# A change to a kernel

A Trainium2 kernel in raw Bass. Each change is traced through the code before it is run; then its result is given, and at the end why.

## The inputs

From the reference program:

~~~python
kernel_name = 'mk_adj_preln_d4_adj_r2_af1c97'
~~~

The reference program's inputs, by name, type and shape:

~~~text
x: float32 [1354, 256]
adj: float32 [1354, 1354]
L0_gnn_weight: float32 [256, 256]
L0_gnn_learnable_diag_1: float32 [256]
L0_gnn_bias: float32 [256]
L1_gnn_W_sa: float32 [256, 256]
L1_gnn_a_sa: float32 [1, 512]
L1_gnn_W_gcnb: float32 [256, 256]
L1_gnn_b_gcnb: float32 [256]
L1_gnn_Wa: float32 [1, 512]
L1_gnn_ba: float32 [1]
L1_gnn_Wb: float32 [1, 512]
L1_gnn_bb: float32 [1]
L2_gnn_W_stack: float32 [2, 256, 512]
L3_gnn_W1: float32 [256, 64]
L3_gnn_W2: float32 [64, 64]
L3_gnn_W3: float32 [256, 64]
L3_gnn_U1: float32 [2, 256, 256]
L3_gnn_U2: float32 [2, 256, 256]
L3_gnn_U3: float32 [2, 256, 256]
L3_gnn_gamma: float32 [256]
L3_gnn_beta: float32 [256]
~~~

## The kernel

This version passes the check below. Parts that the changes do not touch are left out, as marked.

~~~python
from contextlib import ExitStack
import concourse.bass as bass
from concourse import mybir
F32 = mybir.dt.float32
F32R = mybir.dt.float32r
U32 = mybir.dt.uint32
ALU = mybir.AluOpType
ACT = mybir.ActivationFunctionType
AX = mybir.AxisListType
P = 128
N = 1354
NT = -(-N // P)
NP = NT * P
D = 256
KB = D // P
BANK = 512
CHUNKS = [(c, min(BANK, N - c)) for c in range(0, N, BANK)]
# ... lines 18 to 21 left out
PIECES = [(0, 4), (4, 8), (8, NT)]
BASE_BITS = 0x38000000
TOP_BIT = 26
# ... lines 25 to 30 stand in the diff
STR = {name: NT * k for k, name in enumerate(["L2a", "L2b", "A0", "A1"])}
GAL1A = [GA["L1b"] + 2 * t + 2 for t in range(NT)]
GAL1B = [GA["L1b"] + 2 * t + 1 for t in range(NT)]
SCO = {name: NT * k for k, name in enumerate(["L2a", "L2b", "A0", "A1"])}
MSK = {name: NT * k for k, name in enumerate(["L1a", "L2a", "L2b"])}
KEEP = {name: NT * k for k, name in enumerate(["A0", "A1"])}
WPREP = {name: k + 1 for k, name in enumerate(["L0", "L1", "L1r", "L2a", "L2b", "L3q", "L3a"])}
NORM = {name: k + 1 for k, name in enumerate(["L0", "L1", "L2", "L3", "end"])}
def wait(eng, sem, value):
    if isinstance(value, int) and value <= 0:
        return
    eng.wait_ge(sem, value)
def pipeline(eng, *steps, peel=3, first=0, ring=2):
    def turn(t, place, static):
        for lag, step in steps:
            if static and not 0 <= t - lag < NT:
                continue
            step(t - lag, (place - lag) % ring)
    for t in range(first, peel):
        turn(t, t % ring, True)
    if peel < NT:
        assert (NT - peel) % ring == 0
        with eng.Fori(peel, NT - ring + 1, ring) as t:
            for k in range(ring):
                turn(t + k, (peel + k) % ring, False)
    for t in range(NT, NT + max(lag for lag, _ in steps)):
        turn(t, t % ring, True)
# ... lines 58 to 65 left out
def build(nc, x, adjT, w0, d0, b0, w_sa, a_sa, w_gc, b_gc, wa, ba, wb, bb, w_l2, w1, w2, w3, u1, u2, u3, gamma,
          beta, out):
    with ExitStack() as ctx:
        def sb(name, shape, dt=F32, at=ctx):
            return at.enter_context(nc.sbuf_tensor(name, shape, dt))
        def sem(name):
            return ctx.enter_context(nc.semaphore(name))
        X = sb("x_rows", [P, NT, D])
# ... lines 74 to 78 left out
        with ExitStack() as whole:
            FG = sb("feat_fb", [P, NT, 2 * D], F32, whole)
# ... lines 81 to 83 left out
        with ExitStack() as whole:
            L1S = sb("e_strip", [P, 2, NP], F32, whole)
            ADJ = sb("adj_strip", [P, 2, NT, P], F32, whole)
        with ExitStack() as whole:
            UT = sb("u_turned_fb", [P, 2, 4 * KB, P], F32, whole)
        SH = sb("strip_hi_buf", [P, 2, NT, P], F32R)
        SL = sb("strip_lo_buf", [P, 2, NT, P], F32R)
        TMP = sb("tmp", [P, NP])
        with ExitStack() as whole:
            UW = sb("u_weights", [P, KB, 4 * D], F32, whole)
        WH = sb("w_hi_buf", [P, KB, 520], F32R)
        WL = sb("w_lo_buf", [P, KB, 520], F32R)
# ... lines 96 to 102 stand in the diff
        var = sb("var_eps", [P, NT])
        std = sb("std", [P, NT])
# ... lines 105 to 108 left out
        cut, mass, bits, cand, keep, zkept, rkept, target = (small[:, 7 + k, :] for k in range(8))
        den, rden, ra = (small[:, 15 + k, :] for k in range(3))
        nudged, relu_sum, sign_sum, upper, below, above, strict, ties, qlim, short, over, acc, open_, tied, bad = (
# ... lines 112 to 115 left out
        flags = sb("flags", [P, 3])
        real = sb("real_row", [P, 1])
        flag_i = sb("flag_int", [1, 3], U32)
# ... lines 119 to 126 left out
        strip = TMP[:, :].rearrange("p (j i) -> p j i", j=NT)
# ... lines 128 to 146 left out
        with ExitStack() as scope:
            E = sb("e_rows", [P, NT, N], F32, scope)
# ... lines 149 to 151 left out
            with ExitStack() as s5:
                EQ = sb("is_tie", [P, NT, N], mybir.dt.uint8, s5)
# ... lines 154 to 164 left out
        kept_t = [TMP[:, :], ET2[:, :]]
        SC = ctx.enter_context(nc.psum_tensor("scores", [P, 3 * BANK], F32))
        TP = ctx.enter_context(nc.psum_tensor("turned_ps", [P, 3 * BANK], F32))
# ... lines 168 to 184 left out
        projected = sem("projected")
        proj_hi, proj_read = sem("proj_hi"), sem("proj_read")
        strip_hi, strip_lo = sem("strip_hi"), sem("strip_lo")
        gathered, gather_read = sem("gathered"), sem("gather_read")
# ... lines 189 to 193 left out
        ld_u, ld_strip = sem("ld_u"), [sem(f"ld_strip_{b}") for b in range(2)]
        s_gathered, s_scaled, y_from_h = sem("s_gathered"), sem("s_scaled"), sem("y_from_h")
        t_gathered, t_scaled, t_turned, t_copied, t_product, t_done, flag_read = (sem(n) for n in (
            "t_gathered", "t_scaled", "t_turned", "t_copied", "t_product", "t_done", "flag_read"))
        cand_ready, act_step = sem("cand_ready"), sem("act_step")
        flag_ready, flag_sum = sem("flag_ready"), sem("flag_sum")
        general = {name: sem(f"general_{name}") for name in KEEP}
# ... lines 201 to 209 left out
        def w_rows(w):
            return w.rearrange("(k p) n -> p k n", p=P)
        def jrows(tile):
            return tile[:, 0:NP].rearrange("p (j i) -> p j i", j=NT)
# ... lines 214 to 223 left out
            return [(c, n, pbank[r // 2][1 + k][:, 0:2 * n].rearrange("p (k i) -> p k i", k=2),
                     slice(2 * k, 2 * k + 2)) for k in range(banks if n else 0)]
# ... lines 226 to 232 stand in the diff
        t_z, flag_out = TP[:, 2 * BANK:2 * BANK + D], TP[0:1, 2 * BANK + D:2 * BANK + D + 3]
        def cols(t):
            return bass.ds(t * P, P)
        @block.sync
        def _(sp):
            for k, (t0, t1) in enumerate(PIECES):
                sp.dma_start(X[:, t0:t1, :],
                             x[t0 * P:t1 * P, :].rearrange("(t p) d -> p t d", p=P)).then_inc(ld_x[k], 16)
            sp.dma_start(d1[:, :], d0.rearrange("(k p) -> p k", p=P), allow_slow_non_contiguous=True).then_inc(ld_small, 16)
            sp.dma_start(bcast[:, :], b0.rearrange("(a n) -> a n", a=1).broadcast_to([P, D])).then_inc(ld_small, 16)
            sp.dma_start(raw[:, :, 0:D], w_rows(w0)).then_inc(ld_w, 16)
            for t in range(NT):
                sp.dma_start(AT[:, t, :], adjT[t * P:(t + 1) * P, :]).then_inc(ld_adj, 16)
            sp.dma_start(abc[:, :], a_sa.broadcast_to([P, 2 * D])).then_inc(ld_l1, 16)
            sp.dma_start(bgc[:, :], b_gc.rearrange("(a n) -> a n", a=1).broadcast_to([P, D])).then_inc(ld_l1, 16)
            sp.dma_start(bab[:, 0:1], ba.rearrange("(a n) -> a n", a=1).broadcast_to([P, 1])).then_inc(ld_l1, 16)
            sp.dma_start(bab[:, 1:2], bb.rearrange("(a n) -> a n", a=1).broadcast_to([P, 1])).then_inc(ld_l1, 16)
            sp.wait_ge(turned, PJ["L0"] + NT)
            sp.dma_start(raw[:, :, 0:D], w_rows(w_gc)).then_inc(ld_w, 16)
            sp.dma_start(raw[:, :, D + 6:D + 6 + D], w_rows(w_sa)).then_inc(ld_w, 16)
            for c, (w, half) in enumerate([(wa, 0), (wb, 0), (wa, 1), (wb, 1)]):
                sp.dma_start(raw[:, :, D + c:D + c + 1],
                             w[0:1, half * D:(half + 1) * D].rearrange("a (k p) -> p k a", p=P),
                             allow_slow_non_contiguous=True).then_inc(ld_w, 16)
            sp.wait_ge(turned, PJ["L1"] + NT)
            sp.dma_start(raw[:, :, 0:64], w_rows(w1)).then_inc(ld_w, 16)
            sp.dma_start(raw[0:64, 0, 64:128], w2).then_inc(ld_w, 16)
            sp.wait_ge(w12_m, 1)
            sp.dma_start(raw[:, :, 0:2 * D], w_rows(w_l2[0])).then_inc(ld_w, 16)
            sp.wait_ge(strip_lo, STR["L2a"] + NT)
            sp.wait_ge(strip_hi, STR["L2a"] + NT)
            sp.dma_start(raw[:, :, 0:2 * D], w_rows(w_l2[1])).then_inc(ld_w, 16)
            sp.wait_ge(strip_lo, STR["L2b"] + NT)
            sp.wait_ge(strip_hi, STR["L2b"] + NT)
            sp.dma_start(raw[:, :, 128:192], w_rows(w3)).then_inc(ld_w, 16)
# ... lines 268 to 288 stand in the diff
                sp.dma_start(out[t0 * P:full * P, :].rearrange("(t p) d -> p t d", p=P),
                             Y[:, t0:full, :]).then_inc(stored, 16)
            sp.dma_start(out[full * P:N, :], Y[0:N - full * P, full, :]).then_inc(stored, 16)
            sp.wait_ge(stored, 16 * (len(PIECES) + 1))
        LD = {}
        n = 0
        for name, count in (("L0", 1), ("L1", 6), ("L1r", 2), ("L2a", 1), ("L2b", 1), ("L3q", 1), ("L3a", 2)):
# ... lines 296 to 298 left out
        def _(pool):
            pool.memset(ident[:, :], 0.0).then_inc(consts, 1)
            pool.memset(onezero[:, :, :], 0.0).then_inc(consts, 1)
# ... lines 302 to 304 left out
            pool.memset(onezero[:, :, 0:1], 1.0).then_inc(consts, 1)
            pool.memset(same_tile[:, :, 1:9], 1.0).then_inc(consts, 1)
# ... lines 307 to 319 stand in the diff
                    pool.tensor_copy(dst_hi(b), src_hi[:, 0:kb, cols(t)])
                    pool.tensor_copy(dst_lo(b), src_lo[:, 0:kb, cols(t)]).then_inc(q_staged, 1)
                return step
            def q_l2(s0):
                return stage_q(s0, KB, TH, TL, lambda b: QH[:, b, :, :], lambda b: QL[:, b, :, :])
            def q_a(s0):
                return stage_q(s0, 1, TQH, TQL, lambda b: AQH[:, b:b + 1, :], lambda b: AQL[:, b:b + 1, :])
# ... lines 327 to 333 stand in the diff
                pipeline(pool, (0, q_a(SCO[name])))
                if name == "A0":
                    pool.wait_ge(h_rows, 2 * NT)
                    pool.tensor_copy(Y[:, :, :], H[:, :, :]).then_inc(y_from_h, 1)
                    pool.wait_ge(ld_late, 32)
                    pool.tensor_tensor(X[:, :, :], X[:, :, :], bet[:, :].rearrange("p (a d) -> p a d", a=1).broadcast_to(
                        [P, NT, D]), ALU.add).then_inc(x_beta, 1)
        @block.scalar
        def _(act):
            def split_w(name, dst, src):
                act.wait_ge(raw_ready, WPREP[name])
                act.activation(dst, src, ACT.Copy).then_inc(w_hi, 1)
# ... lines 346 to 350 left out
                def step(t, r):
                    wait(act, turned, p0 + t - 3)
                    act.activation(rows_in[:, r:r + 1, :], X[:, bass.ds(t, 1), :], ACT.Relu,
                                   bias=nmr[:, bass.ds(t, 1)], scale=rstd[:, bass.ds(t, 1)]).then_inc(staged, 1)
                return step
            def stage_copy(p0, src):
                def step(t, r):
                    wait(act, turned, p0 + t - 3)
                    act.activation(rows_in[:, r:r + 1, :], src[:, bass.ds(t, 1), :], ACT.Copy).then_inc(staged, 1)
                return step
            def turn(p0):
                def step(t, r):
                    wait(act, turned, p0 + t + 1)
                    wait(act, projected, p0 + t - 2 - r % 2)
                    act.activation(hT_H[:, :, r, :], turned_bank(r % 2), ACT.Copy).then_inc(turn_hi, 1)
                return step
            def evac(p0, *parts):
                def step(t, r):
                    wait(act, projected, p0 + t + 1)
                    ins = None
                    for part in parts:
                        done = part(t, r)
                        ins = ins if done is None else done
                    ins.then_inc(proj_hi, 1)
# ... lines 375 to 392 left out
                def step(t, b):
                    wait(act, masked, MSK[name] + t + 1)
                    wait(act, gathered, GA[name] + t - 1)
                    act.activation(SH[:, b, :, :], jrows(src[b]), ACT.Copy).then_inc(strip_hi, 1)
                return step
            def exp_l2(s0):
                def step(t, b):
                    wait(act, maxed, s0 + t + 1)
                    wait(act, strip_turned, s0 + t - 1)
                    act.activation(expt[b][:, 0:N], SC[:, 0:N], ACT.Exp, bias=nmax[:, bass.ds(t, 1)],
                                   accum_out=zsum[:, bass.ds(t, 1)]).then_inc(exped, 1)
# ... lines 404 to 466 left out
            act.wait_ge(gathered, GA["L2b"] + NT)
            act.wait_ge(gather_read, GA["L2b"] + NT)
# ... lines 469 to 474 left out
            def exp_a(s0):
                def step(t, b):
                    wait(act, maxed, s0 + t + 1)
                    act.activation(E[:, bass.ds(t, 1), :], [SC, TP][b][:, 0:N], ACT.Exp, bias=nmax[:, bass.ds(t, 1)],
                                   accum_out=zsum[:, bass.ds(t, 1)]).then_inc(exped, 1)
                return step
            def coarse(name):
                out2 = UA[:, :, :].rearrange("p t d -> p (t d)")
                before = COARSE_BITS["A0"] if name == "A1" else 0
                with act.Fori(0, COARSE_BITS[name], 1) as i:
                    act.wait_ge(cand_ready, i + (before + 1))
                    for k in range(2 * ACT_TILES):
# ... lines 487 to 489 left out
                        act.activation(out2[:, (k % 2) * N:(k % 2 + 1) * N], E[:, t, :],
                                       [ACT.Relu, ACT.Sign][k % 2], bias=nudged[:, t:t + 1],
                                       accum_out=[relu_sum, sign_sum][k % 2][:, t:t + 1]).then_inc(act_step, 1)
            def strip_of_turned(name):
                def step(t, b):
                    wait(act, strip_turned, SCO[name] + t + 1)
                    wait(act, gathered, GA[name] + t - 1)
                    act.activation(ADJ[:, b, :, :], turned_a[b], ACT.Copy).then_inc(strip_hi, 1)
                return step
            def scale_s(t):
                act.wait_ge(s_gathered, min(t + 2 - t % 2, NT))
                act.activation(FG[:, t, 0:D], s_half(t), ACT.Copy, scale=rrow[:, t:t + 1])
                act.activation(FG[:, t, D:2 * D], s_half(t), ACT.Copy, scale=rcol[:, t:t + 1]).then_inc(s_scaled, 1)
            def scale_t(t):
                act.wait_ge(t_gathered, t + 1)
                if t >= 2:
                    act.wait_ge(t_turned, t - 1)
                act.activation(UR[:, t % 2, 0:D], t_bank(t)[:, 0:D], ACT.Copy, scale=rrow[:, t:t + 1])
                act.activation(UR[:, t % 2, D:2 * D], t_bank(t)[:, D:2 * D], ACT.Copy,
                               scale=rcol[:, t:t + 1]).then_inc(t_scaled, 1)
            def copy_t(t):
                act.wait_ge(t_turned, t + 1)
                if t >= 2:
                    act.wait_ge(t_product, t - 1)
                for b in range(2):
                    ins = act.activation(UT[:, t % 2, 2 * KB * b:2 * KB * (b + 1), :],
                                         OUT[b][:, :].rearrange("p (k i) -> p k i", k=2 * KB), ACT.Copy)
                ins.then_inc(t_copied, 1)
# ... lines 518 to 527 stand in the diff
            act.wait_ge(gather_read, GA["A0"] + NT)
            act.wait_ge(w_lo, WPREP["L3a"])
            project_rows(
                PJ["L3a"], stage_copy(PJ["L3a"], UA), copy_part(lambda t: H[:, bass.ds(t, 1), :], 0, D, D),
# ... lines 532 to 543 stand in the diff
            act.activation(std[:, :], var[:, :], ACT.Sqrt).then_inc(std_ready, 1)
            act.wait_ge(norm_ready, NORM["end"])
# ... lines 546 to 550 left out
        def _(pe):
            def turn(p0):
                def step(t, r):
                    b = r % 2
                    wait(pe, staged, p0 + t + 1)
                    wait(pe, turn_hi, p0 + t - 1)
                    wait(pe, turn_lo, p0 + t - 1)
                    for k in range(KB):
                        ins = pe.transpose(TP[:, BANK * b + k * P:BANK * b + (k + 1) * P],
                                           rows_in[:, r, k * P:(k + 1) * P], ident[:, :])
                    ins.then_inc(turned, 1)
# ... lines 562 to 584 left out
            def project(p0, body):
                def step(t, r):
                    wait(pe, turn_lo, p0 + t + 1)
                    wait(pe, turn_hi, p0 + t + 1)
                    body(t, r).then_inc(projected, 1)
# ... lines 590 to 600 left out
                def step(t, b):
                    wait(pe, strip_hi, STR[name] + t + 1)
                    wait(pe, strip_lo, STR[name] + t + 1)
                    wait(pe, gather_read, GA[name] + t - 1)
                    for c0, fh, fl, n in groups:
                        for m, (left, right) in enumerate([(SH, fh), (SL, fh), (SH, fl)]):
                            for j in range(NT):
                                ins = pe.matmul(OUT[b][:, c0:c0 + n], left[:, b, j, :], right[:, j, 0:n],
                                                start=(m == 0 and j == 0), stop=(m == 2 and j == NT - 1))
                    ins.then_inc(gathered, 1)
# ... lines 611 to 632 left out
                def step(t, b):
                    wait(pe, strip_hi, STR[name] + t + 1)
                    wait(pe, gather_read, GA[name] + t - 1)
                    for j in range(NT):
                        ins = pe.matmul(OUT[b][:, 0:D], ADJ[:, b, j, :], H[:, j, :], start=(j == 0), stop=(j == NT - 1))
                    ins.then_inc(gathered, 1)
                return step
            def scores_l2(s0):
                def step(t, b):
                    wait(pe, q_staged, s0 + t + 1)
                    wait(pe, exped, s0 + t)
                    for c, n in CHUNKS:
                        for m, (q, k2) in enumerate([(QH, TH), (QL, TH), (QH, TL)]):
                            for k in range(KB):
                                ins = pe.matmul(SC[:, c:c + n], q[:, b, k, :], k2[:, KB + k, c:c + n],
                                                start=(m == 0 and k == 0), stop=(m == 2 and k == KB - 1))
                    ins.then_inc(scored, 1)
                return step
            def turn_l2(s0, m0):
                def step(t, b):
                    wait(pe, exped, s0 + t + 1)
                    wait(pe, masked, m0 + t)
                    for j in range(NT):
                        ins = pe.transpose(TP[:, j * P:(j + 1) * P], expt[b][:, j * P:(j + 1) * P], ident[:, :])
                    ins.then_inc(strip_turned, 1)
                return step
            def scores_a(s0):
                def step(t, b):
                    wait(pe, q_staged, s0 + t + 1)
                    wait(pe, exped, s0 + t - 1)
                    for c, n in CHUNKS:
                        for m, (q, k2) in enumerate([(AQH, TQH), (AQL, TQH), (AQH, TQL)]):
                            ins = pe.matmul([SC, TP][b][:, c:c + n], q[:, b, :], k2[:, 1, c:c + n], start=(m == 0),
                                            stop=(m == 2))
                    ins.then_inc(scored, 1)
                return step
            def turn_a(name):
                def step(t, b):
                    wait(pe, kept, KEEP[name] + t + 1)
                    wait(pe, strip_hi, STR[name] + t - 1)
                    for j in range(NT):
                        ins = pe.transpose(turned_a[b][:, j, :], kept_t[b][:, j * P:(j + 1) * P], ident[:, :])
                    ins.then_inc(strip_turned, 1)
# ... lines 676 to 688 left out
            pe.wait_ge(gather_read, GA["L0"] + NT)
# ... lines 690 to 718 left out
            for name in ("L2a", "L2b"):
                pe.wait_ge(w_lo, WPREP[name])
                pe.wait_ge(w12_d, 1)
                pe.wait_ge(gather_read, GA[name])
                pe.wait_ge(masked, MSK[name])
                if name != "L2a":
                    pe.wait_ge(exped, SCO[name])
# ... lines 726 to 728 left out
                pipeline(pe, (0, scores_l2(SCO[name])), (1, turn_l2(SCO[name], MSK[name])), (2, gather(name, one)))
            def gather_s(t):
                pe.wait_ge(ld_strip[t % 2], 16 * (t // 2 + 1))
                for j in range(NT):
# ... lines 733 to 743 stand in the diff
                if t >= 1:
                    pe.wait_ge(t_copied, t)
                for b, rows in enumerate([FG[:, t, :], UR[:, t % 2, :]]):
                    for k in range(2 * KB):
                        ins = pe.transpose(OUT[b][:, k * P:(k + 1) * P], rows[:, k * P:(k + 1) * P], ident[:, :])
                ins.then_inc(t_turned, 1)
            def project_t(t):
                pe.wait_ge(t_copied, t + 1)
                if t >= 1:
                    pe.wait_ge(t_done, t)
                for c in range(4):
                    for k in range(KB):
                        pe.matmul(t_z, UT[:, t % 2, KB * c + k, :], UW[:, k, c * D:(c + 1) * D],
# ... lines 757 to 765 stand in the diff
                blocks_read(PJ["L3a"], t, r)
                turned_blocks(t, r, VQH, VQL, 2)
# ... lines 768 to 774 left out
            for name, pj in (("A0", "L3q"), ("A1", "L3a")):
                pe.wait_ge(proj_read, PJ[pj] + NT)
                pe.wait_ge(proj_hi, PJ[pj] + NT)
                pipeline(pe, (0, scores_a(SCO[name])))
                pe.wait_ge(exped, SCO[name] + NT)
                if name == "A0":
                    pe.wait_ge(h_rows, 2 * NT)
# ... lines 782 to 801 stand in the diff
                    raised(name, 1)
                pipeline(pe, (0, turn_a(name)), (1, gather_whole(name)))
                if name == "A0":
                    pe.wait_ge(w_lo, WPREP["L3a"])
                    pe.wait_ge(gather_read, GA["A0"] + NT)
                    project_rows(PJ["L3a"], proj_l3a)
        @block.vector
        def _(dve):
            seq = [0]
            def then(ins):
                seq[0] += 1
                ins.then_inc(dve_seq, 1)
                dve.wait_ge(dve_seq, seq[0])
            base = {}
            def chain(s, per_tile):
# ... lines 817 to 824 left out
            def norm_stats(name):
# ... lines 826 to 831 left out
                dve.scalar_tensor_tensor(out=nmr[:, :], in0=mv[:, :, 0], scalar=-1.0, in1=rstd[:, :], op0=ALU.mult,
                                         op1=ALU.mult).then_inc(norm_ready, 1)
            def split_w(name, dst, src, hi):
                dve.wait_ge(w_hi, WPREP[name])
                dve.tensor_tensor(dst, src, hi.bitcast(F32), ALU.subtract).then_inc(w_lo, 1)
            def turn(p0):
                def step(t, r):
                    wait(dve, turn_hi, p0 + t + 1)
                    wait(dve, projected, p0 + t - 2 - r % 2)
                    dve.tensor_tensor(hT_L[:, :, r, :], turned_bank(r % 2), hT_H[:, :, r, :].bitcast(F32),
                                      ALU.subtract).then_inc(turn_lo, 1)
                return step
            tick_at = [-1]
            def tick():
                tick_at[0] += 1
                return dve.memset(ticks[:, tick_at[0]:tick_at[0] + 1], 0.0)
            def mark(s):
                tick().then_inc(s, 1)
            def evac(p0, body):
                def step(t, r):
                    wait(dve, projected, p0 + t + 1)
                    wait(dve, proj_hi, p0 + t + 1)
                    body(t, r).then_inc(proj_read, 1)
# ... lines 855 to 862 left out
            def lo(dst, src, hi):
                return dve.tensor_tensor(dst, src, hi.bitcast(F32), ALU.subtract)
            def read(g0, body):
                def step(t, b):
                    wait(dve, gathered, g0 + t + 1)
                    body(t, b).then_inc(gather_read, 1)
                return step
# ... lines 870 to 945 left out
            def read_l1a(t):
# ... lines 947 to 954 left out
                dve.scalar_tensor_tensor(out=U1B[:, t, :], in0=OUT[1][:, 0:D], scalar=ra[:, t:t + 1],
                                         in1=U1B[:, t, :], op0=ALU.mult, op1=ALU.add).then_inc(gather_read, 1)
            def add_piece(k):
                t0, t1 = PIECES[k]
# ... lines 959 to 986 left out
            for name in ("L2a", "L2b"):
                last = name == "L2b"
                if last:
                    dve.wait_ge(gather_read, GA["L2a"] + NT)
                    dve.wait_ge(ld_w, LD["L2b"])
                    mark(raw_ready)
                    split_w("L2b", WL[:, :, 0:2 * D], raw[:, :, 0:2 * D], WH[:, :, 0:2 * D])
                def evac_l2(t, r):
                    ins = lo(row(FL, t), pbank[r % 2][0][:, 0:D], row(FH, t))
# ... lines 996 to 998 left out
                def top(t, b):
                    wait(dve, scored, SCO[name] + t + 1)
                    dve.tensor_reduce(one(nmax, t), SC[:, 0:N], AX.X, ALU.max, negate=True).then_inc(maxed, 1)
                def mask(t, b):
                    wait(dve, strip_turned, SCO[name] + t + 1)
# ... lines 1004 to 1009 stand in the diff
                    link2(t, 1, dve.reciprocal(one(rz, t), one(zsum, t)))
                    link2(t, 2, dve.scalar_tensor_tensor(out=vrow[:, :], in0=OUT[b][:, 0:D], scalar=one(rz, t),
                                                         in1=row(H, t), op0=ALU.mult, op1=ALU.add))
                    ins = dve.scalar_tensor_tensor(out=row(H, t), in0=vrow[:, :], scalar=SLOPE, in1=vrow[:, :],
                                                   op0=ALU.mult, op1=ALU.max)
                    if last:
                        link2(t, 3, ins)
# ... lines 1017 to 1023 stand in the diff
            dve.memset(raw[:, :, 64:128], 0.0)
            dve.memset(raw[:, :, 192:256], 0.0).then_inc(raw_ready, 1)
# ... lines 1026 to 1032 left out
            for name in ("A0", "A1"):
                def top_a(t, b):
                    wait(dve, scored, SCO[name] + t + 1)
                    dve.tensor_reduce(one(nmax, t), [SC, TP][b][:, 0:N], AX.X, ALU.max, negate=True).then_inc(maxed, 1)
                pipeline(dve, (0, top_a))
                dve.wait_ge(exped, SCO[name] + NT)
# ... lines 1039 to 1043 left out
                def search(s, turns, base, own):
                    dve.memset(cut.bitcast(U32), BASE_BITS).then_inc(s, 1)
# ... lines 1046 to 1048 left out
                    def search_turn(i):
                        done = [0]
# ... lines 1051 to 1058 left out
                        if own < NT:
                            dve.tensor_scalar(nudged, cand, -(1.0 - 2.0 ** -20), None,
                                              ALU.mult).then_inc(cand_ready, 1)
# ... lines 1062 to 1070 left out
                        if own < NT:
                            dve.wait_ge(act_step, i * (2 * ACT_TILES) + ((n * COARSE_BITS["A0"] + 1) * 2 * ACT_TILES))
# ... lines 1073 to 1100 left out
                def look_below(s, base):
                    def below_upper(t):
                        if t >= 2:
                            dve.wait_ge(s, base + 2 * t - 1)
                        dve.scalar_tensor_tensor(out=kept_t[t % 2][:, 0:N], in0=E[:, t, :], scalar=upper[:, t:t + 1],
                                                 in1=E[:, t, :], op0=ALU.is_lt, op1=ALU.mult,
                                                 accum_out=below[:, t:t + 1]).then_inc(s, 1)
                    below_upper(0)
                    for t in range(NT):
# ... lines 1110 to 1112 left out
                        dve.max(t8[:, t, :], kept_t[t % 2][:, 0:N]).then_inc(s, 1)
                    done = [base + 2 * NT]
                    dve.wait_ge(s, done[0])
                    def next_step(ins, steps=1):
                        done[0] += steps
                        ins.then_inc(s, 1)
                        dve.wait_ge(s, done[0])
# ... lines 1120 to 1122 left out
                    dve.tensor_reduce(over, m8, AX.X, ALU.add).then_inc(s, 1)
# ... lines 1124 to 1128 left out
                    dve.tensor_reduce(acc, m8, AX.X, ALU.add).then_inc(s, 1)
                    next_step(dve.tensor_tensor(short, m8[:, :, 7], over, ALU.add), 2)
                    next_step(dve.tensor_tensor(acc, acc, short, ALU.add))
                    next_step(dve.tensor_single_scalar(short, acc, 8.0, ALU.is_gt))
                    next_step(dve.tensor_tensor(over, in9[:, :, 0], target, ALU.is_ge))
                    return done[0]
                def mass_above(s, base, dst):
                    dve.tensor_tensor(m8, t8, wide(upper, 8), ALU.is_gt).then_inc(s, 1)
                    dve.wait_ge(s, base + 1)
                    dve.tensor_tensor(m8, m8, t8, ALU.mult).then_inc(s, 1)
                    dve.wait_ge(s, base + 2)
                    dve.tensor_reduce(dst, m8, AX.X, ALU.add).then_inc(s, 1)
                    dve.wait_ge(s, base + 3)
# ... lines 1142 to 1163 stand in the diff
                    m3 = mass_above(m, m2, above)
                    m4 = m3 + 5
                    for k, ins in enumerate([
                            lambda: dve.tensor_tensor(strict, strict, above, ALU.subtract),
                            lambda: dve.tensor_tensor(strict, strict, over, ALU.mult),
                            lambda: dve.tensor_tensor(strict, strict, above, ALU.add),
                            lambda: dve.tensor_tensor(tied, short, over, ALU.max),
                            lambda: dve.tensor_tensor(tied, tied, open_, ALU.mult)], 1):
                        ins().then_inc(m, 1)
                        dve.wait_ge(m, m3 + k)
                    for t in range(NT):
                        dve.tensor_scalar(EQ[:, t, :], E[:, t, :], upper[:, t:t + 1], 0.0, ALU.is_equal, ALU.add,
                                          accum_out=ties[:, t:t + 1]).then_inc(m, 1)
                    dve.wait_ge(m, m4 + NT)
                    m5 = m4 + NT
                    for k, (dst, left, right, op) in enumerate([
                            (acc, upper, ties, ALU.mult), (acc, acc, strict, ALU.add), (acc, acc, target, ALU.is_lt),
# ... lines 1181 to 1202 stand in the diff
                    dve.tensor_scalar(tied, tied, -2.0 * N, 2.0 * N + 1.0, ALU.mult, ALU.add).then_inc(s, 1)
                    dve.wait_ge(s, 3)
                    dve.tensor_tensor(qlim, qlim, acc, ALU.mult).then_inc(s, 1)
# ... lines 1206 to 1212 stand in the diff
                                           ALU.max).then_inc(s, 1)
                    dve.wait_ge(s, 5 + 3 * t + 1)
                    dve.scalar_tensor_tensor(out=tie_row[1], in0=tie_row[0], scalar=qlim[:, t:t + 1],
                                             in1=EQ[:, t, :], op0=ALU.is_ge, op1=ALU.mult).then_inc(s, 1)
                    dve.wait_ge(s, 5 + 3 * t + 2)
                    dve.scalar_tensor_tensor(out=E[:, t, :], in0=tie_row[1], scalar=-2.0, in1=E[:, t, :],
                                             op0=ALU.mult, op1=ALU.add).then_inc(s, 1)
                    dve.wait_ge(s, 5 + 3 * t + 3)
                def keep_e(t, b):
                    wait(dve, strip_turned, SCO[name] + t - 1)
# ... lines 1223 to 1230 stand in the diff
                    wait(dve, kept, KEEP[name] + t + 1)
                    link_a(t, 1, dve.reciprocal(one(rkept, t), one(zkept, t)))
                    if name == "A0":
                        return dve.tensor_scalar(row(UA, t), OUT[b][:, 0:D], one(rkept, t), None, ALU.mult)
                    link_y(t, 1, dve.scalar_tensor_tensor(out=row(Y, t), in0=OUT[b][:, 0:D], scalar=one(rkept, t),
                                                          in1=row(Y, t), op0=ALU.mult, op1=ALU.add))
                    return stat(t, Y)
# ... lines 1238 to 1247 stand in the diff
                    dve.wait_ge(ld_w, LD["L3a"])
                    mark(raw_ready)
# ... lines 1250 to 1258 left out
            for t0, t1 in PIECES:
                dve.wait_ge(fin_a, t1)
# ... lines 1261 to 1263 left out
                dve.tensor_tensor(Y[:, t0:t1, :], Y[:, t0:t1, :], X[:, t0:t1, :], ALU.add).then_inc(fin, 1)
# ... lines 1265 to 1288 left out
~~~

## The check

Each version is built for the chip and then run in the instruction-level simulator with its race detector on. The run must end, and the outputs must be finite and agree with the reference within bounds. A version can fail by a data race, a semaphore race, a deadlock, NaN or inf, wrong values, a read of memory that it has not written, or a refusal by the build. The simulator fills memory that was never written with NaN and refuses most reads of bytes that still belong to an earlier tile. The race detector takes semaphore waits and drains, with what follows from them, as order. Queue order serves between TensorE's matmuls and transposes, except in the row-tile case below; on another engine it does not order a compute instruction's write after an earlier compute instruction's read, whatever the distance. It also counts as data races, when nothing orders them, two engines on one PSUM bank and 32-partition quadrant, reads included; two matmuls from different row tiles of one tiling mode into one bank and quadrant; and two Pool instructions in which different Q7 cores both read or both write the same 16 partitions, the cores being counted from each operand's start partition. A wait on an engine's compute instruction covers its earlier compute instructions. Most reads of SBUF or PSUM bytes last written under another tensor's name are refused, padding included.

## Change 1, to the kernel above

~~~diff
--- before.py
+++ after.py
@@ -25,6 +25,8 @@
 SEARCH_BITS = 27
 COARSE_BITS = {"A0": 5, "A1": 8}
 ACT_TILES = 4
+T_BANKS = 5
+T_FIRST = 2
 DVE_TILES = NT - ACT_TILES
 PJ = {name: NT * k for k, name in enumerate(["L0", "L1", "L2a", "L2b", "L3q", "L3a"])}
 GA = {name: NT * k for k, name in enumerate(["L0", "L1b", "L1a", "L2a", "L2b", "A0", "A1"])}
@@ -96,7 +98,7 @@
         W12 = sb("w12", [P, KB, 64])
         ident = sb("ident", [P, P])
         onezero = sb("onezero", [P, NT, 2])
-        ticks = sb("ticks", [P, 40])
+        ticks = sb("ticks", [P, 48])
         bcast = sb("bcast", [P, D])
         stats = sb("stats", [P, NT, 6])
         mv = sb("mean_var", [P, NT, 2])
@@ -226,7 +228,6 @@
         def s_half(t):
             bank = pbank[0][t // 2] if t < 6 else TP[:, (t // 2 - 3) * BANK:(t // 2 - 2) * BANK]
             return bank[:, (t % 2) * D:(t % 2 + 1) * D]
-        T_BANKS = 5
         def t_bank(t):
             k = t % T_BANKS
             return [SC, TP][k // 3][:, (k % 3) * BANK:(k % 3 + 1) * BANK]
@@ -268,21 +269,27 @@
             sp.wait_ge(gather_read, GA["L2b"] + NT)
             sp.dma_start(gam[:, :], gamma.rearrange("(a n) -> a n", a=1).broadcast_to([P, D])).then_inc(ld_late, 16)
             sp.dma_start(bet[:, :], beta.rearrange("(a n) -> a n", a=1).broadcast_to([P, D])).then_inc(ld_late, 16)
-            def adj_strips(read):
-                for t in range(NT):
-                    if t >= 2:
-                        sp.wait_ge(read, t - 1)
-                    sp.dma_start(ADJ[:, t % 2, :, :], adjT[:, t * P:(t + 1) * P].rearrange("(j p) i -> p j i", p=P)
-                                 ).then_inc(ld_strip[t % 2], 16)
+            def adj_strips(read, tiles, place):
+                for t in tiles:
+                    for chain, tile in read(t):
+                        sp.wait_ge(chain, tile)
+                    sp.dma_start(ADJ[:, place(t) % 2, :, :],
+                                 adjT[:, t * P:(t + 1) * P].rearrange("(j p) i -> p j i", p=P)
+                                 ).then_inc(ld_strip[place(t) % 2], 16)
+            def u_weights():
+                for c, u in enumerate([u1[0], u2[0], u1[1], u2[1]]):
+                    sp.dma_start(UW[:, :, c * D:(c + 1) * D], w_rows(u)).then_inc(ld_u, 16)
+            sp.wait_ge(projected, PJ["L2b"] + NT)
+            u_weights()
             sp.wait_ge(projected, PJ["L3q"] + NT)
-            adj_strips(s_gathered)
+            adj_strips(lambda t: [(s_gathered, t - 1)] if t >= 2 else [], range(NT), lambda t: t)
+            adj_strips(lambda t: [(s_gathered, NT - 1 + t)], range(T_FIRST), lambda t: NT + t)
             sp.wait_ge(strip_turned, SCO["A0"] + NT)
             sp.dma_start(raw[:, :, 0:D], w_rows(u3[0])).then_inc(ld_w, 16)
             sp.dma_start(raw[:, :, D:2 * D], w_rows(u3[1])).then_inc(ld_w, 16)
             sp.wait_ge(projected, PJ["L3a"] + NT)
-            for c, u in enumerate([u1[0], u2[0], u1[1], u2[1]]):
-                sp.dma_start(UW[:, :, c * D:(c + 1) * D], w_rows(u)).then_inc(ld_u, 16)
-            adj_strips(t_gathered)
+            u_weights()
+            adj_strips(lambda t: [(t_gathered, t - 1)] if t >= T_FIRST + 2 else [], range(T_FIRST, NT), lambda t: NT + t)
             for k, (t0, t1) in enumerate(PIECES):
                 sp.wait_ge(fin, k + 1)
                 full = min(t1, N // P)
@@ -307,13 +314,6 @@
             pool.memset(same_tile[:, :, 0:1], 0.0).then_inc(consts, 1)
             pool.affine_select(out=real[:, :], in_=onezero[:, 0, 1:2], compare_op=ALU.is_ge, fill=1.0,
                                base=-(N - (NT - 1) * P), pattern=[[0, 1]], channel_multiplier=1).then_inc(consts, 1)
-            def lo_of_tmp(name, src):
-                def step(t, b):
-                    wait(pool, strip_hi, STR[name] + t + 1)
-                    wait(pool, gathered, GA[name] + t - 1)
-                    pool.tensor_tensor(SL[:, b, :, :], jrows(src[b]), SH[:, b, :, :].bitcast(F32),
-                                       ALU.subtract).then_inc(strip_lo, 1)
-                return step
             def stage_q(s0, kb, src_hi, src_lo, dst_hi, dst_lo):
                 def step(t, b):
                     wait(pool, scored, s0 + t - 1)
@@ -327,7 +327,7 @@
             for name in ("L2a", "L2b"):
                 pool.wait_ge(proj_read, PJ[name] + NT)
                 pool.wait_ge(proj_hi, PJ[name] + NT)
-                pipeline(pool, (0, q_l2(SCO[name])), (2, lo_of_tmp(name, [TMP, TMP])))
+                pipeline(pool, (0, q_l2(SCO[name])))
             for name, pj in (("A0", "L3q"), ("A1", "L3a")):
                 pool.wait_ge(proj_read, PJ[pj] + NT)
                 pool.wait_ge(proj_hi, PJ[pj] + NT)
@@ -518,10 +518,18 @@
             def out_t(t):
                 act.wait_ge(t_product, t + 1)
                 act.activation(Y[:, t, :], t_z, ACT.Copy).then_inc(t_done, 1)
+            def finish_t(t0, t1):
+                scale_t(t0)
+                for t in range(t0, t1):
+                    if t + 1 < t1:
+                        scale_t(t + 1)
+                    copy_t(t)
+                    out_t(t)
             pipeline(act, (0, exp_a(SCO["A0"])))
             coarse("A0")
             for t in range(NT):
                 scale_s(t)
+            finish_t(0, T_FIRST)
             act.wait_ge(projected, PJ["L3q"] + NT)
             pipeline(act, (0, strip_of_turned("A0")))
             split_w("L3a", WH[:, :, 0:2 * D], raw[:, :, 0:2 * D])
@@ -532,12 +540,7 @@
                 turned_part(lambda c, n: TQH[:, :, bass.ds(c, n)], 1))
             pipeline(act, (0, exp_a(SCO["A1"])))
             coarse("A1")
-            scale_t(0)
-            for t in range(NT):
-                if t + 1 < NT:
-                    scale_t(t + 1)
-                copy_t(t)
-                out_t(t)
+            finish_t(T_FIRST, NT)
             act.wait_ge(projected, PJ["L3a"] + NT)
             pipeline(act, (0, strip_of_turned("A1")))
             act.wait_ge(var_ready, NORM["end"])
@@ -733,11 +736,11 @@
                     pe.matmul(s_half(t), ADJ[:, t % 2, j, :], H[:, j, :], start=(j == 0), stop=False)
                 pe.matmul(s_half(t), ident[:, :], H[:, t, :], start=False, stop=True).then_inc(s_gathered, 1)
             def gather_t(t):
-                pe.wait_ge(ld_strip[t % 2], 16 * ([NT - NT // 2, NT // 2][t % 2] + t // 2 + 1))
+                pe.wait_ge(ld_strip[(NT + t) % 2], 16 * ((NT + t) // 2 + 1))
                 if t >= T_BANKS:
                     pe.wait_ge(t_scaled, t - T_BANKS + 1)
                 for j in range(NT):
-                    pe.matmul(t_bank(t), ADJ[:, t % 2, j, :], FG[:, j, :], start=(j == 0), stop=False)
+                    pe.matmul(t_bank(t), ADJ[:, (NT + t) % 2, j, :], FG[:, j, :], start=(j == 0), stop=False)
                 pe.matmul(t_bank(t), ident[:, :], FG[:, t, :], start=False, stop=True).then_inc(t_gathered, 1)
             def turn_t(t):
                 pe.wait_ge(t_scaled, t + 1)
@@ -757,9 +760,8 @@
                                   start=(c == 0 and k == 0), stop=False)
                 pe.matmul(t_z, ident[:, :], Y[:, t, :], start=False, stop=True).then_inc(t_product, 1)
             def raised(name, k):
-                c0, c1 = [(0, 1), (1, 3)][k]
                 pe.wait_ge(flag_ready, 2 * (name == "A1") + k + 1)
-                pe.matmul(flag_out[:, c0:c1], onezero[:, 0, 0:1], flags[:, c0:c1], start=True,
+                pe.matmul(flag_out[:, k:k + 1], onezero[:, 0, 0:1], flags[:, k:k + 1], start=True,
                           stop=True).then_inc(flag_sum, 1)
                 pe.wait_ge(flag_read, 2 * (name == "A1") + k + 1)
             def proj_l3a(t, r):
@@ -782,20 +784,29 @@
                     for t in range(NT):
                         gather_s(t)
                     pe.wait_ge(s_scaled, NT)
+                    for t in range(T_FIRST):
+                        gather_t(t)
+                    pe.wait_ge(ld_u, 16 * 4)
+                    pe.wait_ge(y_from_h, 1)
+                    for t in range(T_FIRST):
+                        turn_t(t)
+                    for t in range(T_FIRST):
+                        project_t(t)
+                    pe.wait_ge(t_done, T_FIRST)
                     raised(name, 0)
                     raised(name, 1)
                 else:
-                    pe.wait_ge(ld_u, 16 * 4)
-                    for t in range(T_BANKS):
+                    pe.wait_ge(ld_u, 16 * 8)
+                    for t in range(T_FIRST, T_FIRST + T_BANKS):
                         gather_t(t)
-                    turn_t(0)
-                    for t in range(NT):
+                    turn_t(T_FIRST)
+                    for t in range(T_FIRST, NT):
                         if t + T_BANKS < NT:
                             gather_t(t + T_BANKS)
                         if t + 1 < NT:
                             turn_t(t + 1)
                         project_t(t)
-                        if t == 3:
+                        if t == T_FIRST + 1:
                             pe.wait_ge(t_done, t + 1)
                             raised(name, 0)
                     pe.wait_ge(t_done, NT)
@@ -1004,6 +1015,10 @@
                     wait(dve, strip_hi, STR[name] + t)
                     wait(dve, strip_lo, STR[name] + t)
                     dve.tensor_tensor(strip, TPS, AT[:, :, cols(t)], ALU.mult).then_inc(masked, 1)
+                def lo_masked(t, b):
+                    wait(dve, strip_hi, STR[name] + t + 1)
+                    wait(dve, gathered, GA[name] + t - 1)
+                    lo(SL[:, b, :, :], strip, SH[:, b, :, :]).then_inc(strip_lo, 1)
                 link2 = chain(dve_tail, 4 if last else 2)
                 def read_l2(t, b):
                     wait(dve, exped, SCO[name] + t + 1)
@@ -1017,7 +1032,7 @@
                         link2(t, 4, dve.tensor_tensor(row(X, t), row(X, t), row(H, t), ALU.add))
                         ins = stat(t, X)
                     return ins
-                pipeline(dve, (0, top), (1, mask), (2, read(GA[name], read_l2)))
+                pipeline(dve, (0, top), (1, mask), (1, lo_masked), (2, read(GA[name], read_l2)))
             dve.wait_ge(gather_read, GA["L2b"] + NT)
             dve.wait_ge(ld_w, LD["L3q"])
             dve.tensor_copy(raw[:, :, 0:64], W12[:, :, :])
@@ -1142,22 +1157,18 @@
                     dve.tensor_tensor(dst, dst, in9[:, :, 0], ALU.add).then_inc(s, 1)
                     dve.wait_ge(s, base + 4)
                     return base + 4
-                def raise_flags(k, *rows):
-                    for c, flag in enumerate(rows, k):
-                        then(dve.tensor_tensor(flag[:, NT - 1:], flag[:, NT - 1:], real[:, :], ALU.mult))
-                        then(dve.tensor_reduce(flags[:, c:c + 1], flag, AX.X, ALU.max))
+                def raised_flag(k, flag, done):
+                    done(dve.tensor_tensor(flag[:, NT - 1:], flag[:, NT - 1:], real[:, :], ALU.mult))
+                    done(dve.tensor_reduce(flags[:, k:k + 1], flag, AX.X, ALU.max))
                     mark(flag_ready)
-                    m = len(rows)
-                    dve.wait_ge(flag_sum, 2 * n + min(k, 1) + 1)
-                    dve.tensor_copy(flag_i[:, k:k + m], flag_out[:, k:k + m]).then_inc(flag_read, 1)
-                    dve.wait_ge(flag_read, 2 * n + min(k, 1) + 1)
-                    return [dve.value_load(flag_i[0:1, c:c + 1], min_val=0, max_val=P) for c in range(k, k + m)]
-                then(dve.memset(tied, 0.0))
-                then(dve.memset(bad, 0.0))
+                    dve.wait_ge(flag_sum, 2 * n + k + 1)
+                    dve.tensor_copy(flag_i[:, k:k + 1], flag_out[:, k:k + 1]).then_inc(flag_read, 1)
+                    dve.wait_ge(flag_read, 2 * n + k + 1)
+                    return dve.value_load(flag_i[0:1, k:k + 1], min_val=0, max_val=P)
                 seq[0] = look_below(dve_seq, seq[0])
                 then(dve.tensor_tensor(open_, short, over, ALU.max))
-                (unsettled,) = raise_flags(0, open_)
-                with dve.If(unsettled >= 1):
+                unsettled = raised_flag(0, open_, then)
+                def settle_ties():
                     m = second_look[name]
                     m1 = mass_above(m, 0, strict)
                     m2 = look_below(m, m1)
@@ -1181,22 +1192,27 @@
                             (bad, strict, target, ALU.is_ge), (bad, bad, acc, ALU.max), (bad, bad, tied, ALU.mult)], 1):
                         dve.tensor_tensor(dst, left, right, op).then_inc(m, 1)
                         dve.wait_ge(m, m5 + k)
-                any_bad, any_tied = raise_flags(1, bad, tied)
-                with dve.If(any_bad >= 1):
-                    g = general[name]
-                    b1 = search(g, SEARCH_BITS, 0, NT)
-                    for t in range(NT):
-                        if t >= 2:
-                            dve.wait_ge(g, b1 + t - 1)
-                        dve.scalar_tensor_tensor(out=kept_t[t % 2][:, 0:N], in0=E[:, t, :], scalar=cut[:, t:t + 1],
-                                                 in1=E[:, t, :], op0=ALU.is_gt, op1=ALU.mult,
-                                                 accum_out=strict[:, t:t + 1]).then_inc(g, 1)
-                    for t in range(NT):
-                        dve.tensor_scalar(EQ[:, t, :], E[:, t, :], cut[:, t:t + 1], None, ALU.is_equal).then_inc(g, 1)
-                    dve.tensor_copy(upper, cut).then_inc(g, 1)
-                    dve.memset(tied, 1.0).then_inc(g, 1)
-                    dve.wait_ge(g, b1 + 2 * NT + 2)
-                with dve.If(any_tied >= 1):
+                    m6 = [m5 + 6]
+                    def step(ins):
+                        m6[0] += 1
+                        ins.then_inc(m, 1)
+                        dve.wait_ge(m, m6[0])
+                    any_bad = raised_flag(1, bad, step)
+                    with dve.If(any_bad >= 1):
+                        g = general[name]
+                        b1 = search(g, SEARCH_BITS, 0, NT)
+                        for t in range(NT):
+                            if t >= 2:
+                                dve.wait_ge(g, b1 + t - 1)
+                            dve.scalar_tensor_tensor(out=kept_t[t % 2][:, 0:N], in0=E[:, t, :], scalar=cut[:, t:t + 1],
+                                                     in1=E[:, t, :], op0=ALU.is_gt, op1=ALU.mult,
+                                                     accum_out=strict[:, t:t + 1]).then_inc(g, 1)
+                        for t in range(NT):
+                            dve.tensor_scalar(EQ[:, t, :], E[:, t, :], cut[:, t:t + 1], None,
+                                              ALU.is_equal).then_inc(g, 1)
+                        dve.tensor_copy(upper, cut).then_inc(g, 1)
+                        dve.memset(tied, 1.0).then_inc(g, 1)
+                        dve.wait_ge(g, b1 + 2 * NT + 2)
                     s = tie_step[name]
                     dve.reciprocal(acc, upper).then_inc(s, 1)
                     dve.tensor_tensor(qlim, target, strict, ALU.subtract).then_inc(s, 1)
@@ -1206,7 +1222,6 @@
                     dve.wait_ge(s, 4)
                     dve.tensor_tensor(qlim, qlim, tied, ALU.add).then_inc(s, 1)
                     dve.wait_ge(s, 5)
-                then(tick())
                 def drop_ties(t):
                     s = tie_step[name]
                     dve.tensor_tensor_scan(tie_row[0], EQ[:, t, :], EQ[:, t, :], 0.0, ALU.add,
@@ -1223,8 +1238,6 @@
                     dve.scalar_tensor_tensor(out=kept_t[b][:, 0:N], in0=E[:, bass.ds(t, 1), :], scalar=one(upper, t),
                                              in1=E[:, bass.ds(t, 1), :], op0=ALU.is_ge, op1=ALU.mult,
                                              accum_out=one(zkept, t)).then_inc(kept, 1)
-                if name == "A1":
-                    dve.wait_ge(t_done, NT)
                 link_a = chain(dve_tail, 1)
                 link_y = chain(dve_mid, 1) if name == "A1" else None
                 def read_a(t, b):
@@ -1238,10 +1251,15 @@
                 def keep_untied(t, b):
                     drop_ties(t)
                     keep_e(t, b)
-                with dve.If(any_tied >= 1):
+                with dve.If(unsettled < 1):
+                    mark(flag_ready)
+                    mark(flag_read)
+                    dve.wait_ge(t_done, T_FIRST if name == "A0" else NT)
+                    pipeline(dve, (0, keep_e), (2, read(GA[name], read_a)), peel=NT)
+                with dve.If(unsettled >= 1):
+                    settle_ties()
+                    dve.wait_ge(t_done, T_FIRST if name == "A0" else NT)
                     pipeline(dve, (0, keep_untied), (2, read(GA[name], read_a)), peel=NT)
-                with dve.If(any_tied < 1):
-                    pipeline(dve, (0, keep_e), (2, read(GA[name], read_a)), peel=NT)
                 dve.wait_ge(gather_read, GA[name] + NT)
                 if name == "A0":
                     dve.wait_ge(y_from_h, 1)
~~~

### Trace

1. Hunks in order, NT = 11.
- Constants: T_BANKS 5 moves up, T_FIRST = 2; `ticks` grows 40 to 48 columns.
- `sync`: `adj_strips` takes tiles and a place; `u_weights()` loads UW twice, first after `sp.wait_ge(projected, PJ["L2b"] + NT)`, again after L3a.
- `pool`: `lo_of_tmp` goes; DVE `lo_masked` writes SL and raises strip_lo.
- `scalar`: `finish_t(0, 2)` in A0, `finish_t(2, 11)` in A1.
- `pe`: `gather_t` counts places; two t tiles run in A0; `raised` handles one column each.
- `vector`: tie settling nests under `unsettled >= 1`; the untied branch marks flag_ready and flag_read; keeps wait for t_done.

2. Strip counts. The s phase uses places 0 to 10: slot 0 gets six loads, slot 1 five. T tile 0 is place 11, slot 1, and waits 16*6; tile 1 is place 12, slot 0, and waits 16*7. Both match. Place 11 overwrites place 9 after s_gathered >= 10, and place 12 overwrites place 10 after s_gathered >= 11. Tile 2 is place 13, slot 1, wait 16*7, count 5+1+1 = 7. The last, t = 10, is place 21, slot 1, wait 16*11; slot 1 holds odd places 1 to 21, eleven loads. Agreement throughout.

3. Do tiles 2 and 3 overwrite ADJ without a t_gathered wait? They follow `sp.wait_ge(projected, PJ["L3a"] + NT)`, and PE issues that projection after the two A0 `gather_t` calls and after gather_read reaches GA["A0"] + NT. The A0 strips in ADJ have been consumed as well. Tile 4 waits t_gathered >= 3, which covers tile 2 in the same slot. Closed.

4. Does the DVE low part race? `mask(t)` writes `strip`; ACT waits masked and raises strip_hi; `lo_masked` waits strip_hi >= STR + t + 1, so the DVE write is completed through ACT before the DVE read. The next `mask` waits strip_lo >= STR + t before overwriting TMP. SL slot t % 2 is guarded by gathered >= GA + t - 1: for t = 2 that is tile 0 gathered. In the turn where lo handles tile 5, tile 3 must be gathered; its gather needs gather_read of tile 2, done two turns before. No cycle appears, and the operands are SBUF on VectorE, which is legal.

5. A0 t tiles. `gather_t(0)` and `(1)` use SC banks 0 and 1 after `pe.wait_ge(s_scaled, NT)`. t_z is TP columns 1024 to 1279, the place of s_half(10), also read before that wait passes. `project_t` needs Y, and `y_from_h` is waited. ACT `copy_t(0)` and `(1)` fill both UT slots; `copy_t(2)` waits t_product >= 1. In A1 `gather_t(5)` returns to bank 0 and waits t_scaled >= 1, already true, while exped covers the new scores. These counts hold.

6. UW needs its bytes. The allocation is `UW = sb("u_weights", [P, KB, 4 * D], F32, whole)` inside an ExitStack that closes before `WH = sb("w_hi_buf", [P, KB, 520], F32R)` and WL. UW is 2*1024*4 = 8192 bytes per partition. WH is 2*520*4 = 4160, WL the same, 8320 together. The freed space is therefore taken by WH (bytes 0 to 4159) and WL (4160 to 8319), and UW lies over all of WH and nearly all of WL. The old code loaded UW only after projected reached PJ["L3a"] + NT, which suits this overlay.

7. When does the first new load start? SP waits `gather_read, GA["L2b"] + NT` and then `projected, PJ["L2b"] + NT` = 33 + 11 = 44. That is the end of the L2b projection, necessarily past once L2b was gathered. The wait for L3q, 44 + 11 = 55, stands one line after `u_weights()`. So the four UW loads go out before the L3q projection is known to have started.

8. Does L3q use WH and WL in that window? DVE, after the same gather_read and `ld_w, LD["L3q"]`, copies W12 into raw, clears raw[:, :, 64:128] and raw[:, :, 192:256] and raises raw_ready; WPREP lists "L3q" as split 6 between L2b and L3a. The `split_w` calls themselves are on lines left out; the printed ones for L2b and L3a go to WH and WL. A split of this 256-column raw into either buffer lies inside UW's bytes.

9. Could anything order them? SP's two waits precede the load, but no ACT or DVE step before L3q waits on ld_u; the first printed ld_u wait is PE's `pe.wait_ge(ld_u, 16 * 4)`, after the s gather. So ACT writing WH, DVE writing WL and PE reading both for L3q are unordered against the UW DMA. The Trainium skill's DMA page gives the completion semaphore as the ordering available, and none is waited on here. The race is between writes first; the later L3q matmul could read bytes last written as UW, and the A0 `project_t` could read UW bytes rewritten as WH.

10. Flags. When nothing is unsettled, DVE marks flag_ready and flag_read without writing flags column 1, and PE still runs `raised(name, 1)` on `flags[:, 1:2]`. Whether an earlier memset covers that column is in lines left out. PSUM column 1 is then read by nobody, so a NaN there would stay put. This comes in A0, after L3q.

11. The remaining flag counts: `raised_flag(0)` in A1 waits flag_sum >= 3; A0 raised two. The branch adds one mark each to flag_ready and flag_read, matching the tied branch. t_done reaches 2 before PE raises A0's flags and 11 by the end of A1's t work. No deadlock.

12. The earliest fault expected is the UW load over WH and WL during L3q's preparation, unordered on any schedule. The flag column comes later and is uncertain. The forecast is a data race, with the unseen destination of L3q's split as the remaining doubt.

Verdict before the run: it fails with a data race (chance of passing: 14 in 100).

### Result

The version read memory that it had not written, or went out of bounds.

~~~text
RuntimeError: Attempt to read data for sbuf tensor flags (id: 39) accessed memory that's uninitialized
~~~

## Trying a fix

Step 10 found it: the refused `flags` is column 1, read by `raised(name, 1)` after the untied branch marked `flag_ready` without writing it. A repair can supply a write to `flags[:, 1:2]` that completes before the signal; that branch is the only one lacking it.

~~~diff
--- before.py
+++ after.py
@@ -1253,5 +1253,5 @@
                     keep_e(t, b)
                 with dve.If(unsettled < 1):
-                    mark(flag_ready)
+                    dve.memset(flags[:, 1:2], 0.0).then_inc(flag_ready, 1)
                     mark(flag_read)
                     dve.wait_ge(t_done, T_FIRST if name == "A0" else NT)
~~~

The memset itself raises `flag_ready`, so PE reads column 1 only once it is written, and every count stays the same. In A1 the memset follows PE's A0 read through the waits on `gathered`. The remaining risk is a second fault that the stop hid, such as the early UW load over WH and WL; the left-out L3q split likely goes to VQH and VQL, which would clear it. Chance of passing: 80 in 100.

The patched version passed the check.

The patched version passed, so the unwritten column was the only fault that the check reports; it was not run on a chip. The patch meets the rule: the untied branch now writes the column before it signals, in place of one tick. No printed line uses the sum of that column there, so by the printed code the write changes no output and serves only the check. It adds no wait and keeps the whole change. PE still sums a column that nobody reads there. That L3q's split goes to `VQH` and `VQL` was a guess at left-out lines, marked as likely.

## Why change 1 failed

The rule comes from the check: a matmul's read of memory never written is refused, whether or not a result depends on it. The semaphore says that the column may be read, not that it has bytes. Before the change `raise_flags(1, bad, tied)` stood outside every branch and wrote the column in every run. In the untied branch nobody reads `flag_out[:, 1:2]`, so by the code a chip would multiply stale bytes into an unused PSUM column.

The trace in hindsight. Step 10 found the place, then left it open as a question of left-out lines, and step 12 ranked it "uncertain". Step 10's "a NaN there would stay put" passed over that the check refuses the read itself, whoever uses the result. The diff pointed to the answer: it puts the only printed writer of column 1 behind `unsettled >= 1`, while PE's `raised(name, 1)` has no such condition.

Steps 9 and 12 were false in their conclusion. Step 6 read the overlay of `UW` on `WH` and `WL` correctly, 8192 against 8320 bytes, and step 7 the time of the early load; step 8 named L3q's split into those buffers only as a possibility, but step 9 took it as given. Its destination is not printed; of the splits near it, only those of L2b and L3a are. The early load, repeated by a second `u_weights()` after L3a, was a sign that the first had been placed on purpose around L3a's use. The patched version keeps the early load, and the simulator's race detector accepts it; that says nothing about the chip. Step 12's "unordered on any schedule" had no ground. Step 4 has a slip that does not change its conclusion: the gather of tile 3 waits `gather_read` >= GA + 2, which is the read of tile 1, not of tile 2.

To carry over. When a write moves into a runtime branch and the other branch only raises the semaphore, check that whatever an engine which does not branch then reads has been written on both paths, in the branch or before it.
